# A change to a kernel

A Trainium2 kernel in Tile for eight cores. Each change is traced through the code before it is run; then its result is given, and at the end why.

## The inputs

From the reference program:

~~~python
kernel_name = 'mk_flamingo_gated_d1_seqx_r4_d8b72b'
~~~

The reference program's inputs, by name, type and shape, before any split over the cores:

~~~text
x: bfloat16 [8, 512, 256]
ctx_1024: bfloat16 [8, 1024, 256]
g_xattn: bfloat16 [1]
g_ffn: bfloat16 [1]
L0_xattn_cos: bfloat16 [1024, 32]
L0_xattn_sin: bfloat16 [1024, 32]
L0_xattn_ln_lat_g: bfloat16 [256]
L0_xattn_ln_lat_b: bfloat16 [256]
L0_xattn_ln_ctx_g: bfloat16 [256]
L0_xattn_ln_ctx_b: bfloat16 [256]
L0_xattn_Wq: bfloat16 [256, 1024]
L0_xattn_Wkv: bfloat16 [256, 2048]
L0_xattn_Wo: bfloat16 [1024, 256]
L0_xattn_bo: bfloat16 [256]
L0_ffn_router_w: bfloat16 [64, 256]
L0_ffn_correction_bias: bfloat16 [64]
L0_ffn_up_w: bfloat16 [64, 256, 128]
L0_ffn_down_w: bfloat16 [64, 128, 256]
L0_ffn_shared_up_w: bfloat16 [256, 512]
L0_ffn_shared_down_w: bfloat16 [512, 256]
~~~

## The kernel

This version passes the check below.

~~~python
from contextlib import ExitStack
import concourse.bass as bass
import concourse.tile as tile
from concourse import mybir
from concourse.masks import make_identity
F32 = mybir.dt.float32
BF = mybir.dt.bfloat16
ACT = mybir.ActivationFunctionType
ALU = mybir.AluOpType
AX = mybir.AxisListType
PSUM = bass.MemoryType.PSUM
DRAM = bass.MemoryType.DRAM
CLIP = 11.0
E_LO = 2.789468092868925e-10
R_MAX_BITS = 0x49742400
EPS = 1e-5
def input_shard_spec():
    b = ("core_a", "core_b", "hbm")
    return {"x": (b, None, None), "ctx_1024": (b, None, None)}
def run(tc, ins, outs, safe, fxp):
    nc = tc.nc
    V, S, G, T, SY = nc.vector, nc.scalar, nc.gpsimd, nc.tensor, nc.sync
    out = outs[0]
    def after(ins_, dep):
        tc.add_manual_dep(ins_.ins, dep.ins.name,
                          mybir.DependencyInfo(mybir.DependencyClass.Sync, mybir.DependencyReason.DATA),
                          reason="pace the load")
    es = ExitStack()
    con = es.enter_context(tc.tile_pool(name="con", bufs=1))
    pp = es.enter_context(tc.tile_pool(name="pp", bufs=2, space=PSUM))
    dr = es.enter_context(tc.tile_pool(name="dr", bufs=1, space=DRAM))
    eb = ExitStack()
    pb = eb.enter_context(tc.tile_pool(name="pb", bufs=1, side="right"))
    wb = eb.enter_context(tc.tile_pool(name="wb", bufs=2, side="right"))
    ea = ExitStack()
    pa = ea.enter_context(tc.tile_pool(name="pa", bufs=1))
    wa = ea.enter_context(tc.tile_pool(name="wa", bufs=2))
    idf = con.tile([128, 128], F32, name="idf")
    idb = con.tile([128, 128], BF, name="idb")
    make_identity(nc, idf[:])
    G.tensor_copy(idb[:], idf[:])
    mhalf = con.tile([128, 4], F32, name="mhalf")
    V.memset(mhalf[:], -0.5)
    warm = con.tile([128, 2], F32, name="warm")
    S.activation(warm[:], mhalf[:, 0:2], ACT.Exp)
    kT = pb.tile([128, 8, 1024], BF, name="kT")
    zw = kT[:, 0, 0:512]
    V.memset(zw, 0.0)
    sgn = con.tile([128, 1], F32, name="sgn")
    for r in range(4):
        V.memset(sgn[r * 32:(r + 1) * 32, :], -1.0 if r % 2 == 0 else 1.0)
    ctx = pa.tile([128, 8, 256], BF, name="ctx")
    x = pa.tile([128, 4, 256], BF, name="x")
    wkv = pa.tile([128, 2, 2048], BF, name="wkv")
    wq = pb.tile([128, 2, 1024], BF, name="wq")
    wo = con.tile([128, 8, 256], BF, name="wo")
    cs = pa.tile([128, 2, 8, 32], BF, name="cs")
    lnp = pa.tile([128, 4, 2], BF, name="lnp")
    gts = con.tile([128, 2], BF, name="gts")
    bo = pa.tile([128, 256], BF, name="bo")
    rw = con.tile([64, 256], BF, name="rw")
    cbias = con.tile([128, 64], BF, name="cbias")
    upw = con.tile([128, 64, 2, 128], BF, name="upw")
    dnw = con.tile([128, 64, 256], BF, name="dnw")
    suw = con.tile([128, 2, 512], BF, name="suw")
    sdw = con.tile([128, 4, 256], BF, name="sdw")
    cin = ins["ctx_1024"][0, :, :].rearrange("(p i) d -> p i d", i=8)
    for c in range(4):
        SY.dma_start(out=ctx[:, 2 * c:2 * c + 2, :], in_=cin[:, 2 * c:2 * c + 2, :])
    S.dma_start(out=cs[:, 0], in_=ins["L0_xattn_cos"][:, :].rearrange("(p i) d -> p i d", i=8))
    S.dma_start(out=cs[:, 1], in_=ins["L0_xattn_sin"][:, :].rearrange("(p i) d -> p i d", i=8))
    S.dma_start(out=x[:], in_=ins["x"][0, :, :].rearrange("(p i) d -> p i d", i=4))
    for j, nm in enumerate(("ln_ctx_g", "ln_ctx_b", "ln_lat_g", "ln_lat_b")):
        G.dma_start(out=lnp[:, j, :], in_=ins["L0_xattn_" + nm][:].rearrange("(p h) -> p h", h=2))
    wkvv = ins["L0_xattn_Wkv"][:, :].rearrange("(p h) c -> p h c", h=2)
    wqv = ins["L0_xattn_Wq"][:, :].rearrange("(p h) c -> p h c", h=2)
    SY.dma_start(out=wkv[:, :, 0:512], in_=wkvv[:, :, 0:512])
    SY.dma_start(out=wq[:, :, 0:512], in_=wqv[:, :, 0:512])
    SY.dma_start(out=wkv[:, :, 1024:1536], in_=wkvv[:, :, 1024:1536])
    SY.dma_start(out=wkv[:, :, 512:1024], in_=wkvv[:, :, 512:1024])
    SY.dma_start(out=wkv[:, :, 1536:2048], in_=wkvv[:, :, 1536:2048])
    SY.dma_start(out=wq[:, :, 512:1024], in_=wqv[:, :, 512:1024])
    SY.dma_start(out=gts[:, 0:1], in_=ins["g_xattn"][None, :].to_broadcast([128, 1]))
    SY.dma_start(out=gts[:, 1:2], in_=ins["g_ffn"][None, :].to_broadcast([128, 1]))
    SY.dma_start(out=bo[:], in_=ins["L0_xattn_bo"][None, :].to_broadcast([128, 256]))
    def late_loads():
        SY.dma_start(out=cbias[:], in_=ins["L0_ffn_correction_bias"][None, :].to_broadcast([128, 64]))
        SY.dma_start(out=rw[:], in_=ins["L0_ffn_router_w"][:, :])
        SY.dma_start(out=wo[:], in_=ins["L0_xattn_Wo"][:, :].rearrange("(k p) c -> p k c", p=128))
        SY.dma_start(out=suw[:], in_=ins["L0_ffn_shared_up_w"][:, :].rearrange("(p h) c -> p h c", h=2))
        SY.dma_start(out=sdw[:], in_=ins["L0_ffn_shared_down_w"][:, :].rearrange("(k p) c -> p k c", p=128))
    def load_experts(c, dep):
        e0 = c * 8
        a = G.dma_start(out=upw[:, e0:e0 + 8],
                        in_=ins["L0_ffn_up_w"][e0:e0 + 8].rearrange("e (p h) c -> p e h c", h=2))
        b = G.dma_start(out=dnw[:, e0:e0 + 8], in_=ins["L0_ffn_down_w"][e0:e0 + 8].rearrange("e p c -> p e c"))
        after(a, dep)
        after(b, dep)
    from concourse.mybir import EngineType as ET
    es.enter_context(tc.manual_schedule(engines={ET.PE, ET.Activation, ET.DVE}))
    def ln_stats(pool, src, tiles, nm):
        n = len(tiles)
        st = pool.tile([128, n, 6], F32, name=nm + "st")
        mv = pool.tile([128, n, 2], F32, name=nm + "mv")
        for k, i in enumerate(tiles):
            V.bn_stats(st[:, k, :], src[:, i, :])
        for k in range(n):
            V.bn_aggr(mv[:, k, :], st[:, k, :])
        return mv
    ln32 = pa.tile([128, 4, 2], F32, name="ln32")
    chat = pa.tile([128, 8, 256], BF, name="chat")
    ctxT = pa.tile([128, 2, 1024], BF, name="ctxT")
    latT = pb.tile([128, 2, 512], BF, name="latT")
    cs4 = pa.tile([128, 2, 8, 4, 32], BF, name="cs4")
    for c in range(2):
        S.copy(cs4[:, c], cs[:, c].unsqueeze(2).to_broadcast([128, 8, 4, 32]))
    csT = pa.tile([128, 2, 1024], BF, name="csT")
    def cs_half(c, half):
        pt = pp.tile([128, 512], BF, name="pt", tag="gen")
        for i in range(4):
            T.transpose(pt[:, i * 128:(i + 1) * 128], cs4[:, c, half * 4 + i].rearrange("p r d -> p (r d)"), idb[:])
        S.copy(csT[:, c, half * 512:(half + 1) * 512], pt[:])
    csp = {}
    def cs_tr(half):
        pt = csp[half] = pp.tile([128, 512], BF, name="ptc", tag="sc")
        for i in range(4):
            T.transpose(pt[:, i * 128:(i + 1) * 128], cs4[:, 1, half * 4 + i].rearrange("p r d -> p (r d)"), idb[:])
    def cs_ev(half):
        V.tensor_scalar(csT[:, 1, half * 512:(half + 1) * 512], csp[half][:], sgn[:, 0:1], None, ALU.mult)
    lst = {}
    def stats(q):
        mv = ln_stats(pa, ctx, (2 * q, 2 * q + 1), f"c{q}")
        ve = pa.tile([128, 2], F32, name=f"cve{q}")
        V.tensor_scalar(ve[:], mv[:, :, 1], EPS, None, ALU.add)
        rs = pa.tile([128, 2], F32, name=f"crs{q}")
        G.tensor_tensor(rs[:], ve[:], mhalf[:, 0:2], ALU.pow)
        lst[q] = (mv, rs)
    def hat(q):
        mv, rs = lst[q]
        for k in range(2):
            i = 2 * q + k
            V.tensor_scalar(chat[:, i, :], ctx[:, i, :], mv[:, k, 0:1], rs[:, k:k + 1], ALU.subtract, ALU.mult)
    def ctx_tr(q):
        pt = pp.tile([128, 2, 256], BF, name="pt", tag="gen")
        for h in range(2):
            for k in range(2):
                T.transpose(pt[:, h, k * 128:(k + 1) * 128], chat[:, 2 * q + k, h::2], idb[:])
        for h in range(2):
            S.activation(ctxT[:, h, q * 256:(q + 1) * 256], pt[:, h, :], ACT.Identity,
                         bias=ln32[:, 1, h:h + 1], scale=ln32[:, 0, h:h + 1])
    xst = {}
    def x_stats():
        mv = ln_stats(pa, x, range(4), "x")
        ve = pa.tile([128, 4], F32, name="xve")
        V.tensor_scalar(ve[:], mv[:, :, 1], 1.0 + EPS, EPS * EPS, ALU.mult, ALU.add)
        rs = pa.tile([128, 4], F32, name="xrs")
        G.tensor_tensor(rs[:], ve[:], mhalf[:], ALU.pow)
        xst[0] = (mv, rs)
    xhat = pa.tile([128, 4, 256], BF, name="xhat")
    def x_hat():
        mv, rs = xst[0]
        for i in range(4):
            V.tensor_scalar(xhat[:, i, :], x[:, i, :], mv[:, i, 0:1], rs[:, i:i + 1], ALU.subtract, ALU.mult)
    def lat_half(h):
        pt = pp.tile([128, 512], BF, name="ptl", tag="sc")
        for i in range(4):
            T.transpose(pt[:, i * 128:(i + 1) * 128], xhat[:, i, h::2], idb[:])
        if h == 0:
            S.activation(latT[:, h, :], pt[:], ACT.Identity, bias=ln32[:, 3, h:h + 1], scale=ln32[:, 2, h:h + 1])
        else:
            V.tensor_scalar(latT[:, h, :], pt[:], ln32[:, 2, h:h + 1], ln32[:, 3, h:h + 1], ALU.mult, ALU.add)
    th = con.tile([128, 2], F32, name="th")
    vv = pb.tile([128, 8, 16, 65], BF, name="vv")
    G.memset(vv[:, :, :, 64:65], 1.0)
    qT = pb.tile([128, 8, 512], BF, name="qT")
    attnT = [con.tile([128, 8, 256], BF, name=f"attnT{i}") for i in range(2)]
    po_, rot = {}, [0]
    def ptile(nm):
        rot[0] += 1
        if not po_ and rot[0] % 3 == 0:
            return pp.tile([128, 512], F32, name=nm, tag="y", bufs=1)
        return pp.tile([128, 512], F32, name=nm, tag="gen")
    def vpiece(c, st, act=False):
        pv = ptile("pv")
        for h in range(2):
            T.matmul(pv[:], ctxT[:, h, st * 128:(st + 1) * 128], wkv[:, h, 1024 + c * 512:1024 + (c + 1) * 512],
                     start=(h == 0), stop=(h == 1))
        dst = vv[:, st, c * 8:(c + 1) * 8, 0:64]
        s_ = pv[:].rearrange("p (a b) -> p a b", b=64)
        if act or st % 2 == 0:
            S.copy(dst, s_)
        else:
            V.tensor_copy(dst, s_)
    krs = {}
    def kpiece(p, c):
        if c == 0:
            krs[p] = wa.tile([128, 1024], BF, name="kr")
        kr = krs[p]
        pk = ptile("pk")
        for h in range(2):
            T.matmul(pk[:], wkv[:, h, p * 128:(p + 1) * 128], ctxT[:, h, c * 512:(c + 1) * 512],
                     start=(h == 0), stop=(h == 1))
        S.copy(kr[:, c * 512:(c + 1) * 512], pk[:])
        if c == 1:
            ks = wa.tile([128, 1024], BF, name="ks")
            krs[p] = (kr, ks)
            for b in range(4):
                o = b ^ 1
                (SY if b % 2 == 0 else G).dma_start(out=ks[b * 32:(b + 1) * 32, :], in_=kr[o * 32:(o + 1) * 32, :])
    def qpiece(p, hf):
        pq = ptile("pq") if hf == 0 else pp.tile([128, 512], F32, name="pq", tag="gen")
        n0 = hf * 256
        for h in range(2):
            T.matmul(pq[:, 0:256], wq[:, h, p * 128:(p + 1) * 128], latT[:, h, n0:n0 + 256], start=(h == 0), stop=(h == 1))
        V.tensor_copy(qT[:, p, n0:n0 + 256], pq[:, 0:256])
    def rope1(p):
        t1 = wa.tile([128, 1024], BF, name="t1")
        dep = V.tensor_tensor(t1[:], krs[p][0][:], csT[:, 0, :], ALU.mult)
        if p >= 3:
            load_experts(p - 3, dep)
        krs[p] = (t1, krs[p][1])
    def rope2(p):
        t1, ks = krs[p]
        t2 = wa.tile([128, 1024], BF, name="t2")
        V.tensor_tensor(t2[:], ks[:], csT[:, 1, :], ALU.mult)
        krs[p] = (t1, t2)
    def rope3(p):
        t1, t2 = krs.pop(p)
        V.tensor_tensor(kT[:, p, :], t1[:], t2[:], ALU.add)
    rcs = con.tile([128, 2, 8, 2, 2, 1], F32, name="rcs")
    sc_, pe_, pc_, av_, at_ = {}, {}, {}, {}, {}
    def dec(g):
        return g // 32, (g // 4) % 8, g % 4
    def qk(g):
        hf, p, u = dec(g)
        sc = pp.tile([128, 2, 2, 256], F32, name="sc", tag="sc")
        for s2 in range(2):
            st = 2 * u + s2
            for hh in range(2):
                a = hh * 64
                T.matmul(sc[:, hh, s2, :], kT[a:a + 64, p, st * 128:(st + 1) * 128],
                         qT[a:a + 64, p, hf * 256:hf * 256 + 256], start=True, stop=True)
        sc_[g] = sc
    def expo(g):
        sc = sc_.pop(g)
        pe = wb.tile([128, 2, 2, 256], BF, name="pe", bufs=3)
        S.activation(pe[:], sc[:], ACT.Exp, bias=-CLIP, scale=0.125)
        pe_[g] = pe
    def clip(g):
        pc = wb.tile([128, 2, 2, 256], BF, name="pc", bufs=4)
        V.tensor_scalar(pc[:], pe_.pop(g)[:], 1.0, E_LO, ALU.min, ALU.max)
        pc_[g] = pc
    def avm(g):
        hf, p, u = dec(g)
        if u == 0:
            av_[0] = pp.tile([128, 2, 2, 65], F32, name="av", tag="av", bufs=1)
        av, pc = av_[0], pc_.pop(g)
        for s2 in range(2):
            for hh in range(2):
                for nt in range(2):
                    T.matmul(av[:, hh, nt, :], pc[:, hh, s2, nt * 128:(nt + 1) * 128],
                             vv[:, 2 * u + s2, 2 * p + hh, :], start=(u + s2 + hh + nt == 0),
                             stop=(u == 3 and s2 == 1), skip_group_check=True)
        if u == 3:
            rc = rcs[:, hf, p]
            V.reciprocal(rc, av[:, :, :, 64:65])
            attn = wb.tile([128, 2, 2, 64], BF, name="attn")
            V.tensor_tensor(attn[:].rearrange("p n h d -> p h n d"), av[:, :, :, 0:64],
                            rc.to_broadcast([128, 2, 2, 64]), ALU.mult)
            at_[g] = attn
    def fin(g):
        hf, p, u = dec(g)
        attn = at_.pop(g)
        pt = pp.tile([128, 256], BF, name="pta", tag="gen")
        for nt in range(2):
            T.transpose(pt[:, nt * 128:(nt + 1) * 128], attn[:, nt].rearrange("p h d -> p (h d)"), idb[:])
        V.tensor_copy(attnT[hf][:, p, :], pt[:])
    def wo_acc(hf, p):
        if p == 0:
            po_[hf] = pp.tile([128, 2, 256], F32, name="po", tag="y", bufs=1)
        for nt in range(2):
            T.matmul(po_[hf][:, nt, :], attnT[hf][:, p, nt * 128:(nt + 1) * 128], wo[:, p, :],
                     start=(p + nt == 0), stop=(p == 7), skip_group_check=True)
    def exact(hf):
        for p in range(8):
            attn = wb.tile([128, 2, 2, 64], BF, name="attn")
            for hh in range(2):
                a = hh * 64
                for nt in range(2):
                    n0 = hf * 256 + nt * 128
                    sc = pp.tile([128, 2, 512], F32, name="sc", tag="sc")
                    for c in range(2):
                        T.matmul(sc[:, c, :], qT[a:a + 64, p, n0:n0 + 128], kT[a:a + 64, p, c * 512:(c + 1) * 512],
                                 start=True, stop=True)
                    sc1 = sc[:].rearrange("p a b -> p (a b)")
                    cl = wb.tile([128, 1024], F32, name="cl", bufs=1)
                    V.tensor_scalar(cl[:], sc1, 8.0 * CLIP, -8.0 * CLIP, ALU.min, ALU.max)
                    nm = wb.tile([128, 1], F32, name="nm")
                    V.tensor_reduce(nm[:], cl[:], AX.X, ALU.max)
                    V.tensor_scalar(nm[:], nm[:], -0.125, None, ALU.mult)
                    pe = wb.tile([128, 1024], BF, name="pe")
                    S.activation(pe[:], cl[:], ACT.Exp, bias=nm[:, 0:1], scale=0.125)
                    pt = pp.tile([128, 1024], BF, name="pt", tag="gen")
                    for st in range(8):
                        T.transpose(pt[:, st * 128:(st + 1) * 128], pe[:, st * 128:(st + 1) * 128], idb[:])
                    pc = wb.tile([128, 1024], BF, name="pc")
                    V.tensor_copy(pc[:], pt[:])
                    av = pp.tile([128, 65], F32, name="av", tag="av", bufs=1)
                    for st in range(8):
                        T.matmul(av[:], pc[:, st * 128:(st + 1) * 128], vv[:, st, 2 * p + hh, :],
                                 start=(st == 0), stop=(st == 7))
                    rr = wb.tile([128, 1], F32, name="rr")
                    V.reciprocal(rr[:], av[:, 64:65])
                    V.tensor_scalar(attn[:, nt, hh, :], av[:, 0:64], rr[:, 0:1], None, ALU.mult)
            at_[hf * 32 + p * 4] = attn
            fin(hf * 32 + p * 4)
            wo_acc(hf, p)
    def spin(n):
        pz = pp.tile([128, 512], F32, name="pz", tag="av", bufs=1)
        for _ in range(n):
            T.matmul(pz[:], zw[:, 0:128], zw, start=True, stop=True)
    spin(9)
    S.copy(ln32[:, 0:2], lnp[:, 0:2])
    stats(0)
    stats(1)
    hat(0)
    ctx_tr(0)
    cs_half(0, 0)
    spin(1)
    stats(2)
    hat(1)
    ctx_tr(1)
    cs_half(0, 1)
    stats(3)
    hat(2)
    cs_tr(0)
    ctx_tr(2)
    hat(3)
    cs_tr(1)
    ctx_tr(3)
    kpiece(0, 0)
    x_stats()
    S.copy(ln32[:, 2:4], lnp[:, 2:4])
    cs_ev(0)
    cs_ev(1)
    kpiece(0, 1)
    vpiece(0, 0, True)
    vpiece(0, 1, True)
    vpiece(0, 2, True)
    x_hat()
    rope1(0)
    lat_half(0)
    lat_half(1)
    kpiece(1, 0)
    rope2(0)
    qpiece(0, 0)
    kpiece(1, 1)
    rope3(0)
    vpiece(0, 3)
    late_loads()
    S.activation(th[:], gts[:], ACT.Tanh)
    xb = con.tile([128, 4, 256], F32, name="xb")
    def make_xb():
        tbo = pa.tile([128, 256], F32, name="tbo", tag="tbo")
        V.tensor_scalar(tbo[:], bo[:], th[:, 0:1], None, ALU.mult)
        dep = G.tensor_tensor(xb[:], x[:], tbo[:].unsqueeze(1).to_broadcast([128, 4, 256]), ALU.add)
        load_experts(6, dep)
        load_experts(7, dep)
    fills = {}
    def put(slot, *fs):
        fills.setdefault(slot, []).extend(fs)
    lates = {}
    def late(slot, *fs):
        lates.setdefault(slot, []).extend(fs)
    put(0, lambda: vpiece(0, 4))
    late(0, lambda: rope1(1))
    late(1, lambda: rope2(1))
    late(1, lambda: rope3(1))
    put(1, lambda: vpiece(0, 5), lambda: kpiece(2, 0))
    put(2, lambda: kpiece(2, 1), lambda: qpiece(1, 0))
    late(3, lambda: rope1(2))
    late(5, lambda: rope2(2))
    late(5, lambda: rope3(2))
    put(3, lambda: vpiece(0, 6))
    put(4, lambda: vpiece(0, 7))
    put(5, lambda: qpiece(2, 0))
    for p in range(3, 8):
        put(4 * p - 9, lambda p=p: kpiece(p, 0))
        put(4 * p - 8, lambda p=p: kpiece(p, 1))
        put(4 * p - 6, lambda p=p: qpiece(p, 0))
        late(6 if p == 3 else 4 * p - 7, lambda p=p: rope1(p))
        late(4 * p - 5, lambda p=p: rope2(p))
        late(4 * p - 5, lambda p=p: rope3(p))
    for i, s0 in enumerate((6, 9, 10, 13, 14, 17, 18, 21)):
        put(s0, lambda i=i: vpiece(1, i))
    for p in range(8):
        put(28 + 4 * p, lambda p=p: qpiece(p, 1))
    late(27, make_xb)
    rT = con.tile([128, 2, 64], F32, name="rT")
    rwf = pa.tile([64, 256], F32, name="rwf", tag="tbo")
    def make_rT():
        pt = pp.tile([128, 2, 64], F32, name="ptr", tag="gen")
        for h in range(2):
            T.transpose(pt[:, h, :], rwf[:, h::2], idf[0:64, 0:64])
        V.tensor_copy(rT[:], pt[:])
    late(24, lambda: load_experts(5, V.tensor_copy(rwf[:], rw[:])))
    put(26, make_rT)
    x1 = con.tile([128, 4, 256], F32, name="x1")
    xTb = [con.tile([128, 2, 256], BF, name=f"xTb{i}") for i in range(2)]
    cBs = {}
    def trans(hf, pool, pf):
        mv1 = pf.tile([128, 2, 2], F32, name=f"mv1{hf}")
        st1 = pf.tile([128, 2, 6], F32, name=f"st1{hf}")
        vt = pf.tile([128, 2], F32, name=f"vt{hf}")
        frs = pf.tile([128, 2], F32, name=f"frs{hf}")
        def x1_(nt):
            V.scalar_tensor_tensor(x1[:, 2 * hf + nt, :], po_[hf][:, nt, :], th[:, 0:1], xb[:, 2 * hf + nt, :],
                                   ALU.mult, ALU.add)
        def bn_(nt):
            V.bn_stats(st1[:, nt, :], x1[:, 2 * hf + nt, :])
        x1_(0)
        yield
        x1_(1)
        yield
        bn_(0)
        yield
        bn_(1)
        V.bn_aggr(mv1[:, 0, :], st1[:, 0, :])
        V.bn_aggr(mv1[:, 1, :], st1[:, 1, :])
        V.tensor_scalar(vt[:], mv1[:, :, 1], EPS, None, ALU.add)
        G.tensor_tensor(frs[:], vt[:], mhalf[:, 0:2], ALU.pow)
        yield
        yield
        xn = pf.tile([128, 2, 256], F32, name="xn", tag="xn")
        for i in range(2):
            V.tensor_scalar(xn[:, i, :], x1[:, 2 * hf + i, :], mv1[:, i, 0:1], frs[:, i:i + 1],
                            ALU.subtract, ALU.mult)
            yield
        xTf = pf.tile([128, 2, 256], F32, name="xTf", tag="xTf")
        pt = pp.tile([128, 2, 256], F32, name="ptf", tag="gen")
        for h in range(2):
            for i in range(2):
                T.transpose(pt[:, h, i * 128:(i + 1) * 128], xn[:, i, h::2], idf[:])
        yield
        for h in range(2):
            V.tensor_copy(xTf[:, h], pt[:, h])
            yield
        G.tensor_copy(xTb[hf][:], xTf[:])
        plg = pp.tile([128, 2, 64], F32, name="plg", tag="gen")
        for i in range(2):
            for h in range(2):
                T.matmul(plg[:, i, :], xTf[:, h, i * 128:(i + 1) * 128], rT[:, h, :], start=(h == 0), stop=(h == 1))
        tl = lambda n, *sh, dt=F32: pf.tile([128, *sh], dt, name=n, tag="r_" + n)
        sco = tl("sco", 2, 64)
        S.activation(sco[:], plg[:], ACT.Exp, scale=-1.0)
        yield
        sfc = tl("sfc", 2, 64)
        V.tensor_scalar(sco[:], sco[:], 1.0, None, ALU.add)
        yield
        V.reciprocal(sco[:, 0, :], sco[:, 0, :])
        yield
        V.reciprocal(sco[:, 1, :], sco[:, 1, :])
        G.tensor_tensor(sfc[:], sco[:], cbias[:].unsqueeze(1).to_broadcast([128, 2, 64]), ALU.add)
        yield
        a = sfc[:].rearrange("p i (g e) -> p (i g) e", e=8)
        t8 = tl("t8", 16, 8)
        for k in range(16):
            V.max(t8[:, k, :], a[:, k, :])
            if k % 4 == 3:
                yield
        gs = tl("gs", 2, 8)
        V.tensor_tensor(gs[:].rearrange("p i g -> p (i g)"), t8[:, :, 0], t8[:, :, 1], ALU.add)
        g8 = tl("g8", 2, 8)
        for i in range(2):
            V.max(g8[:, i, :], gs[:, i, :])
        gm = tl("gm", 2, 8)
        V.tensor_tensor(gm[:], gs[:], g8[:, :, 3:4].to_broadcast([128, 2, 8]), ALU.is_ge)
        yield
        msk = tl("msk", 2, 64)
        V.tensor_tensor(msk[:].rearrange("p i (g e) -> p (i g) e", e=8), a,
                        gm[:].rearrange("p i g -> p (i g)").unsqueeze(2).to_broadcast([128, 16, 8]), ALU.mult)
        m8, rp = tl("m8", 2, 8), tl("rep", 2, 64)
        for i in range(2):
            V.max(m8[:, i, :], msk[:, i, :])
        yield
        for i in range(2):
            V.match_replace(rp[:, i, :], m8[:, i, :], msk[:, i, :], -1e30)
        w = tl("w", 2, 64)
        V.tensor_tensor(w[:], rp[:], msk[:], ALU.is_lt)
        yield
        V.tensor_tensor(w[:], w[:], sco[:], ALU.mult)
        ws = tl("ws", 2)
        V.tensor_reduce(ws[:], w[:], AX.X, ALU.add)
        yield
        V.tensor_scalar(ws[:], ws[:], 1e-20, 0.4, ALU.add, ALU.mult)
        wr = tl("wr", 2, 1)
        V.reciprocal(wr[:, :, 0], ws[:])
        cmb = tl("cmb", 2, 64, dt=BF)
        V.tensor_tensor(cmb[:], w[:], wr[:].to_broadcast([128, 2, 64]), ALU.mult)
        yield
        yield
        pc = pp.tile([64, 256], BF, name="pcT", tag="gen")
        for i in range(2):
            T.transpose(pc[:, i * 128:(i + 1) * 128], cmb[:, i, :], idb[:])
        yield
        cT = con.tile([64, 256], BF, name="cT")
        V.tensor_copy(cT[:], pc[:])
        cd = dr.tile([64, 256], BF, name=f"cd{hf}")
        SY.dma_start(out=cd[:], in_=cT[:])
        cB = pool.tile([128, 64, 256], BF, name=f"cB{hf}")
        cBs[hf] = cB
        e0 = 0
        for n in (2, 2, 4, 8, 8, 8, 8, 8, 8, 8):
            SY.dma_start(out=cB[:, e0:e0 + n, :], in_=cd[e0:e0 + n, :].unsqueeze(0).to_broadcast([128, n, 256]))
            e0 += n
    NE = 68
    pools = {}
    class Ffn:
        def __init__(self, t0, nt, steps, ytag, lag):
            self.t0, self.nt, self.blocks, self.lag = t0, nt, steps, lag
            self.y, self.ytag = None, ytag
            self.j = 0
            self.hs, self.qs = {}, {}
        def up(self, j):
            bl, tag, pool = self.blocks[j]
            work = pools[pool]
            n, hf, N = len(bl), self.t0 // 2, self.nt * 128
            n0 = (self.t0 % 2) * 128
            sc = pp.tile([128, n, N], F32, name="u", tag=tag)
            for k, b in enumerate(bl):
                for h in range(2):
                    wt = suw[:, h, b * 128:(b + 1) * 128] if b < 4 else upw[:, b - 4, h, :]
                    T.matmul(sc[:, k, :], wt, xTb[hf][:, h, n0:n0 + N], start=(h == 0), stop=(h == 1))
            r = work.tile([128, n, N], BF, name="r")
            S.activation(r[:], sc[:], ACT.Relu)
            if bl[-1] < 4:
                hh = work.tile([128, n, N], BF, name="hh")
                if pool == "f":
                    S.activation(hh[:], r[:], ACT.Square)
                else:
                    V.tensor_tensor(hh[:], r[:], r[:], ALU.mult)
                self.hs[j] = hh
            else:
                q = work.tile([128, n, N], BF, name="q")
                if hf == 0 and pool == "f" and j % 2:
                    S.activation(q[:], r[:], ACT.Square)
                else:
                    V.tensor_tensor(q[:], r[:], r[:], ALU.mult)
                self.qs[j] = q
        def mul(self, j):
            if j not in self.qs:
                return
            bl, tag, pool = self.blocks[j]
            n, hf, N = len(bl), self.t0 // 2, self.nt * 128
            n0 = (self.t0 % 2) * 128
            hh = pools[pool].tile([128, n, N], BF, name="hh")
            V.tensor_tensor(hh[:], self.qs.pop(j)[:], cBs[hf][:, bl[0] - 4:bl[0] - 4 + n, n0:n0 + N], ALU.mult)
            self.hs[j] = hh
        def down(self, j):
            hh = self.hs.pop(j)
            if self.y is None:
                self.y = pp.tile([128, self.nt, 256], F32, name=f"y{self.t0}", tag=self.ytag, bufs=1)
            for k, b in enumerate(self.blocks[j][0]):
                wt = sdw[:, b, :] if b < 4 else dnw[:, b - 4, :]
                for i in range(self.nt):
                    T.matmul(self.y[:, i, :], hh[:, k, i * 128:(i + 1) * 128], wt,
                             start=(b == 0 and i == 0), stop=(b == NE - 1), skip_group_check=True)
        def step(self):
            nj = len(self.blocks)
            j = self.j
            if j >= nj + self.lag:
                return False
            if self.lag > 1 and 1 <= j <= nj:
                self.mul(j - 1)
            if j < nj:
                self.up(j)
            if self.lag == 1 and j < nj:
                self.mul(j)
            if j >= self.lag:
                self.down(j - self.lag)
            self.j += 1
            return True
        def finish(self, flag=False):
            while self.step():
                pass
            t0, nt = self.t0, self.nt
            n = nt * 256
            yo = con.tile([128, n + (2 if flag else 0)], BF, name=f"yo{t0}")
            V.scalar_tensor_tensor(yo[:, 0:n], self.y[:].rearrange("p a b -> p (a b)"), th[:, 1:2],
                                   x1[:, t0:t0 + nt, :].rearrange("p a b -> p (a b)"), ALU.mult, ALU.add)
            if flag:
                V.tensor_reduce(yo[:, n:n + 2], rcs[:].rearrange("p a b c d o -> p a (b c d o)"), AX.X, ALU.max)
            return yo
    def emit(t0, nt, yo):
        n = nt * 256
        w = yo.shape[1]
        ev = pg.tile([128, 8, w], BF, name=f"ev{t0}", tag=f"ev{nt}")
        with tc.collective(replica_groups=[list(range(8))], shared_outs=[ev[:]], sems=1) as cc:
            (recv,) = cc.sems
            inc = cc.remote_dma_broadcast_einops(ev[:], yo[:], remote_sem=recv, repeat="R p f -> S p R f")
            cc.wait_inc(recv, inc, acquire=[ev[:]])
        SY.dma_start(out=out[:, :, :].rearrange("r (p i) d -> p r (i d)", i=4)[:, :, t0 * 256:t0 * 256 + n],
                     in_=ev[:, :, 0:n])
        return ev
    def close():
        eg.close()
        ef.close()
        es.close()
    if safe:
        for s in sorted(set(fills) | set(lates)):
            for f in fills.get(s, []) + lates.get(s, []):
                f()
        ea.close()
        ef = ExitStack()
        pf = ef.enter_context(tc.tile_pool(name="pf", bufs=1, reuse_waits="tile"))
        wf = ef.enter_context(tc.tile_pool(name="wf", bufs=3, reuse_waits="tile"))
        exact(0)
        for _ in trans(0, pf, pf):
            pass
        exact(1)
        eb.close()
        eg = ExitStack()
        pg = eg.enter_context(tc.tile_pool(name="pg", bufs=1, side="right", reuse_waits="tile"))
        wg = eg.enter_context(tc.tile_pool(name="wg", bufs=3, side="right", reuse_waits="tile"))
        pools["g"] = wg
        for _ in trans(1, pg, pf):
            pass
        for t0 in (0, 2):
            f = Ffn(t0, 2, [(list(range(b, b + 4)), "sc", "g") for b in range(0, NE, 4)], "y", 1)
            emit(t0, 2, f.finish())
        close()
        return None
    LAG = 4
    st = {}
    fA = Ffn(0, 2, [([2 * j, 2 * j + 1], "sc", "f") for j in range(34)], "av", 2)
    for g in range(64):
        if g == 34:
            ea.close()
            ef = ExitStack()
            pf = ef.enter_context(tc.tile_pool(name="pf", bufs=1, reuse_waits="tile"))
            wf = ef.enter_context(tc.tile_pool(name="wf", bufs=3, reuse_waits="tile"))
            pools["f"] = wf
            st["t"] = trans(0, pf, pf)
        if g % 2 == 0:
            qk(g)
            qk(g + 1)
        expo(g)
        for f in fills.get(g, ()):
            f()
        if g >= 1:
            clip(g - 1)
        if g % 4 == 1 and g >= 9:
            fin(g - 6)
        if g >= LAG:
            avm(g - LAG)
        if g % 4 == 2 and g >= 10:
            wo_acc(*dec(g - 7)[0:2])
        for f in lates.get(g, ()):
            f()
        if g >= 39:
            next(st["t"], None)
    next(st["t"], None)
    clip(63)
    fA.up(0)
    fA.up(1)
    avm(60)
    fin(59)
    avm(61)
    avm(62)
    avm(63)
    wo_acc(1, 6)
    fA.up(2)
    fin(63)
    fA.down(0)
    wo_acc(1, 7)
    fA.j = 3
    eb.close()
    eg = ExitStack()
    pg = eg.enter_context(tc.tile_pool(name="pg", bufs=1, side="right", reuse_waits="tile"))
    wg = eg.enter_context(tc.tile_pool(name="wg", bufs=3, side="right", reuse_waits="tile"))
    pools["g"] = wg
    for _ in trans(1, pg, pf):
        fA.step()
    bl = [[0, 1, 2, 3]] + [list(range(b, b + 8)) for b in range(4, 60, 8)] + [[60, 61, 62, 63], [64, 65], [66, 67]]
    tags = ["sc"] * 9 + ["gen"] * 2
    f2 = Ffn(2, 1, [(b, "sc", "g") for b in bl[:-3] + [list(range(60, 68))]], "y", 2)
    f3 = Ffn(3, 1, [(b, t, "g") for b, t in zip(bl, tags)], "av", 2)
    def handoff(fa, fb):
        while fa.j < len(fa.blocks):
            fa.step()
        for _ in range(2):
            fa.step()
            fb.mul(fb.j - 1)
            fb.up(fb.j)
            fb.j += 1
    handoff(fA, f2)
    f2.step()
    f2.step()
    evA = emit(0, 2, fA.finish(flag=True))
    handoff(f2, f3)
    f3.step()
    f3.step()
    emit(2, 1, f2.finish())
    fm = con.tile([128, 1], F32, name="fm")
    V.tensor_reduce(fm[:], evA[:, :, 512:514], AX.XY, ALU.max)
    for _ in range(2):
        f3.step()
    pt = pp.tile([1, 128], F32, name="ptg", tag="gen")
    T.transpose(pt[:], fm[:], idf[:])
    f3.step()
    fx = fxp.tile([1, 1], F32, name="fx")
    V.tensor_reduce(fx[:], pt[:], AX.X, ALU.max)
    while f3.j < 9:
        f3.step()
    f3.mul(8)
    f3.up(9)
    f3.up(10)
    f3.mul(9)
    f3.down(7)
    f3.mul(10)
    f3.down(8)
    f3.down(9)
    f3.down(10)
    f3.j = 13
    emit(3, 1, f3.finish())
    close()
    return fx
def kernel(tc, ins, outs):
    nc = tc.nc
    with tc.tile_pool(name="fxp", bufs=1) as fxp:
        fx = run(tc, ins, outs, False, fxp)
        rv = nc.values_load(fx[:].bitcast(mybir.dt.int32), skip_runtime_bounds_check_because="only compared")
        with tc.If(rv >= R_MAX_BITS):
            run(tc, ins, outs, True, fxp)
~~~

## The check

Each version is built for the chip and then run in the instruction-level simulator with its race detector on. The run must end, and the outputs must be finite and agree with the reference within bounds. A version can fail by a data race, a semaphore race, a deadlock, NaN or inf, wrong values, a read of memory that it has not written, or a refusal by the build. The simulator fills memory that was never written with NaN and refuses most reads of bytes that still belong to an earlier tile. Tile gives a tile its slot at its first write; tiles of one tag take their slots in the order in which the code first writes them, while other ready work may be reordered; a deadlock over slots is found when the kernel is built.

## Change 1, to the kernel above

~~~diff
--- before.py
+++ after.py
@@ -149,26 +149,27 @@
             S.activation(ctxT[:, h, q * 256:(q + 1) * 256], pt[:, h, :], ACT.Identity,
                          bias=ln32[:, 1, h:h + 1], scale=ln32[:, 0, h:h + 1])
     xst = {}
-    def x_stats():
-        mv = ln_stats(pa, x, range(4), "x")
-        ve = pa.tile([128, 4], F32, name="xve")
+    def x_stats(q):
+        mv = ln_stats(pa, x, (2 * q, 2 * q + 1), f"x{q}")
+        ve = pa.tile([128, 2], F32, name=f"xve{q}")
         V.tensor_scalar(ve[:], mv[:, :, 1], 1.0 + EPS, EPS * EPS, ALU.mult, ALU.add)
-        rs = pa.tile([128, 4], F32, name="xrs")
-        G.tensor_tensor(rs[:], ve[:], mhalf[:], ALU.pow)
-        xst[0] = (mv, rs)
+        rs = pa.tile([128, 2], F32, name=f"xrs{q}")
+        G.tensor_tensor(rs[:], ve[:], mhalf[:, 0:2], ALU.pow)
+        xst[q] = (mv, rs)
     xhat = pa.tile([128, 4, 256], BF, name="xhat")
-    def x_hat():
-        mv, rs = xst[0]
-        for i in range(4):
-            V.tensor_scalar(xhat[:, i, :], x[:, i, :], mv[:, i, 0:1], rs[:, i:i + 1], ALU.subtract, ALU.mult)
-    def lat_half(h):
-        pt = pp.tile([128, 512], BF, name="ptl", tag="sc")
-        for i in range(4):
-            T.transpose(pt[:, i * 128:(i + 1) * 128], xhat[:, i, h::2], idb[:])
-        if h == 0:
-            S.activation(latT[:, h, :], pt[:], ACT.Identity, bias=ln32[:, 3, h:h + 1], scale=ln32[:, 2, h:h + 1])
-        else:
-            V.tensor_scalar(latT[:, h, :], pt[:], ln32[:, 2, h:h + 1], ln32[:, 3, h:h + 1], ALU.mult, ALU.add)
+    def x_hat(q):
+        mv, rs = xst[q]
+        for k in range(2):
+            i = 2 * q + k
+            V.tensor_scalar(xhat[:, i, :], x[:, i, :], mv[:, k, 0:1], rs[:, k:k + 1], ALU.subtract, ALU.mult)
+    def x_tr(q, tag):
+        pt = pp.tile([128, 2, 256], BF, name="ptl", tag=tag)
+        for h in range(2):
+            for k in range(2):
+                T.transpose(pt[:, h, k * 128:(k + 1) * 128], xhat[:, 2 * q + k, h::2], idb[:])
+        n0 = q * 256
+        S.activation(latT[:, 0, n0:n0 + 256], pt[:, 0, :], ACT.Identity, bias=ln32[:, 3, 0:1], scale=ln32[:, 2, 0:1])
+        V.tensor_scalar(latT[:, 1, n0:n0 + 256], pt[:, 1, :], ln32[:, 2, 1:2], ln32[:, 3, 1:2], ALU.mult, ALU.add)
     th = con.tile([128, 2], F32, name="th")
     vv = pb.tile([128, 8, 16, 65], BF, name="vv")
     G.memset(vv[:, :, :, 64:65], 1.0)
@@ -227,6 +228,13 @@
     def rope3(p):
         t1, t2 = krs.pop(p)
         V.tensor_tensor(kT[:, p, :], t1[:], t2[:], ALU.add)
+    def rope_first():
+        t1, ks = krs.pop(0)
+        t2 = wa.tile([128, 1024], BF, name="t2")
+        for c in range(2):
+            sl = slice(c * 512, (c + 1) * 512)
+            V.tensor_tensor(t2[:, sl], ks[:, sl], csT[:, 1, sl], ALU.mult)
+            V.tensor_tensor(kT[:, 0, sl], t1[:, sl], t2[:, sl], ALU.add)
     rcs = con.tile([128, 2, 8, 2, 2, 1], F32, name="rcs")
     sc_, pe_, pc_, av_, at_ = {}, {}, {}, {}, {}
     def dec(g):
@@ -339,23 +347,21 @@
     cs_tr(1)
     ctx_tr(3)
     kpiece(0, 0)
-    x_stats()
+    x_stats(0)
     S.copy(ln32[:, 2:4], lnp[:, 2:4])
     cs_ev(0)
     cs_ev(1)
     kpiece(0, 1)
+    x_hat(0)
+    x_tr(0, "sc")
     vpiece(0, 0, True)
     vpiece(0, 1, True)
+    rope1(0)
+    qpiece(0, 0)
     vpiece(0, 2, True)
-    x_hat()
-    rope1(0)
-    lat_half(0)
-    lat_half(1)
     kpiece(1, 0)
-    rope2(0)
-    qpiece(0, 0)
     kpiece(1, 1)
-    rope3(0)
+    rope_first()
     vpiece(0, 3)
     late_loads()
     S.activation(th[:], gts[:], ACT.Tanh)
@@ -403,8 +409,11 @@
         for h in range(2):
             T.transpose(pt[:, h, :], rwf[:, h::2], idf[0:64, 0:64])
         V.tensor_copy(rT[:], pt[:])
-    late(24, lambda: load_experts(5, V.tensor_copy(rwf[:], rw[:])))
-    put(26, make_rT)
+    late(25, lambda: load_experts(5, V.tensor_copy(rwf[:], rw[:])))
+    put(30, make_rT)
+    late(22, lambda: x_stats(1))
+    late(24, lambda: x_hat(1))
+    put(26, lambda: x_tr(1, "gen"))
     x1 = con.tile([128, 4, 256], F32, name="x1")
     xTb = [con.tile([128, 2, 256], BF, name=f"xTb{i}") for i in range(2)]
     cBs = {}
~~~

### Trace

1. The hunks, in diff order.
 - `x_stats(q)`, `x_hat(q)`: LN of x is done two row tiles at a time, with `pa` tiles x{q}st, x{q}mv, xve{q}, xrs{q}; `xst[q]` replaces `xst[0]`.
 - `x_tr(q, tag)` replaces `lat_half(h)`: one [128,2,256] BF PSUM tile under tag "sc" or "gen", filling columns q*256..q*256+255 of both halves of `latT`.
 - `rope_first` is new: t2 and `kT[:, 0]` in two column halves, popping `krs[0]`.
 - Prologue: half 0 of x only; `rope1(0)`, `qpiece(0, 0)` and `rope_first()` move.
 - Slots: the `rwf` copy goes from late 24 to late 25 and `make_rT` from put 26 to put 30; new are late 22 `x_stats(1)`, late 24 `x_hat(1)`, put 26 `x_tr(1, "gen")`.

2. Statistics by half. q=0 covers tiles 0,1; q=1 covers 2,3. `ln_stats` gives mv [128,2,2], `ve` and `rs` are [128,2], and `mhalf[:, 0:2]` matches. `x_hat(1)` has i=2,3 with k=0,1, so mv and rs are indexed within 2. The pow operands are all in SBUF, so GpSimd may take them. The names differ by q, so no tag is shared between halves. `rs` and mv are written before `x_hat` reads them. Closed.

3. `x_tr` indices. `pt[:, h, k*128:(k+1)*128]` receives the transpose of `xhat[:, 2*q+k, h::2]`, that is 128 columns of tile 2q+k. Old column i*128+r of `latT[:, h]` was tile i, row r; new column q*256+k*128+r is tile 2q+k, row r. The layout is identical. Bias and scale keep index 3/2 with h, and `ln32[:, 2:4]` is copied before `x_hat(0)`. The tile is 1024 bytes per partition, within one bank. ScalarE and VectorE both read that bank; the Trainium skill's PSUM page calls two engines on one bank and quadrant a collision, reads included. Both reads are of one tile, and Tile serializes a same-bank pair of two engines within a tensor. Closed by that rule.

4. Do all `latT` reads find their columns written? `qpiece(p, 0)` reads columns 0:256, written by `x_tr(0, "sc")` before `qpiece(0, 0)`. `qpiece(p, 1)` reads 256:512 at slots 28+4p, the first being 28; `x_tr(1)` is in fills of 26. `x_stats(1)` at late 22 precedes `x_hat(1)` at late 24, which precedes 26. The safe path runs the same slots sorted. Closed. `pa` is open until `g == 34`, so x, xhat and the new tiles are alive.

5. `rope_first`. `rope1(0)` leaves `krs[0] = (t1, ks)`, with ks set by `kpiece(0, 1)` earlier. For c=0 and 1 the slices are 0:512 and 512:1024 of ks, csT, t1, t2 and kT. `csT[:, 1]` halves come from `cs_ev(0)` and `cs_ev(1)`. Each sum reads the product just written, and Tile tracks the dependency. The pop of key 0 happens once, since `rope2(0)` and `rope3(0)` are gone. `kpiece(1, *)` takes the second of two kr/ks slots. Closed.

6. Tag "sc" in the prologue: ptc(0), ptc(1), then ptl. ptl takes ptc(0)'s slot, released by `cs_ev(0)`, which VectorE meets before `x_hat(0)`. Closed.

7. The moved `rwf`. Two tiles carry one tag in a pool with `bufs=1`:
 `rwf = pa.tile([64, 256], F32, name="rwf", tag="tbo")` and `tbo = pa.tile([128, 256], F32, name="tbo", tag="tbo")`.
 Is the one slot free when `tbo` is first written? Before the change: `rwf` written at late 24, read by `make_rT` in fills of 26, `tbo` written at late 27, so the reader preceded the second writer. After the change: `rwf` is written at late 25, `tbo` at late 27 through `V.tensor_scalar(tbo[:], bo[:], th[:, 0:1], None, ALU.mult)`, and the reader `T.transpose(pt[:, h, :], rwf[:, h::2], idf[0:64, 0:64])` is only in fills of 30. First writes follow code order, so `rwf` holds the slot and the VectorE write of `tbo` must wait for the TensorE transposes of slot 30.

8. Can TensorE reach slot 30's transposes while VectorE stands at late 27? `tc.manual_schedule(engines={ET.PE, ET.Activation, ET.DVE})` names both engines, which is read here as keeping their code order. TensorE's work after late 27 follows.
 - g=28: `qk(28)`, `qk(29)` need `expo(26)` and `expo(27)`. pe has 3 slots; pe 27 needs `clip(24)`, done at g=25. Fine. `qpiece(0, 1)` takes a "gen" tile pq, and its evacuation is `V.tensor_copy(qT[:, p, n0:n0 + 256], pq[:, 0:256])`, on VectorE after `tbo`. `avm(24)` needs `clip(24)`: fine.
 - g=29: `fin(23)`, since 29 % 4 is 1, takes the second "gen" tile pta; the attn tile came from `avm(23)` at g=27, before the lates. Its copy `V.tensor_copy(attnT[hf][:, p, :], pt[:])` is also after `tbo`. `avm(25)` needs `clip(25)` from g=26: fine.
 - g=30: `qk(30)` and `qk(31)` need `expo(28)` and `expo(29)`, whose pe slots need `clip(25)` and `clip(26)`, issued at g=26 and g=27 before the lates. Fine. Then `make_rT` asks for "gen" tile ptr.

9. Count the "gen" slots: `pp` has `bufs=2`, and "gen" carries no override. In order: ptl at 26, pq at 28, pta at 29, ptr at 30. ptr needs pq's slot, which is freed only by the VectorE copy of slot 28. That copy stands behind `tbo` on VectorE, `tbo` waits for the release of `rwf`, and that release waits for the transposes into ptr. The ring is: `tbo` write → `rwf` transposes → pq copy → `tbo` write.

10. Could something break the ring? `rT` has no other writer, and `rwf` has no other slot. If VectorE could pass the two copies ahead of `tbo`, the ring would open; the manual schedule lists DVE, so it does not on this reading. Both copies are on VectorE, not on `nc.any`. In the safe run slots 25, 27, 28, 30 come without `fin`, so ptr would take ptl's slot, already read, and the ring would not close there; but the fast run is always built first.

11. Remaining place: `rT` is first read by `plg` in `trans`, stepped from g=39, well after 30, so the later `make_rT` causes no stale read.

12. Weighing. The LN split, the transposed layout and `rope_first` keep their values and orders. The single fault is the moved reader of `rwf` past the write of `tbo` in a one-slot tag, closed into a cycle by the two "gen" slots. It does not depend on timing, and a deadlock over slots is found when the kernel is built. The forecast is a deadlock; the only doubt is the exact ordering meant by the manual schedule.

Verdict before the run: it deadlocks (chance of passing: 4 in 100).

### Result

The version deadlocked.

~~~text
concourse.bass_interp.DeadlockException: Deadlock detected!
Tile tbo_1112 (needed by I-1113, InstTensorScalarPtr from kernel.py::371) is waiting for a slot of tag 'tbo' (without tag= or offset=, a tile's tag is its name) of pool 'pa' (bufs=1); all of that tag's slots are held by rwf_384.
Tile pe_1172 (needed by I-1173, InstActivation from kernel.py::255) is waiting for a slot of tag 'pe' (without tag= or offset=, a tile's tag is its name) of pool 'wb' (bufs=3); all of that tag's slots are held by pe_1097, pe_1129, pe_1146.
Tile ptr_1174 (needed by I-1175, InstMatmult from kernel.py::410) is waiting for a slot of tag 'gen' of pool 'pp' (bufs=2); all of that tag's slots are held by pq_1131, pta_1150.
If the tiles on a line above must be live at the same time, raise bufs= for their tag or give some of them another tag.
Core 0, ins I-1114, InstTensorTensor from kernel.py::372 deadlocked waiting for instruction I-1113, InstTensorScalarPtr from kernel.py::371 to complete in instruction I-1114
Core 0, ins I-1115, InstDMACopy from kernel.py::94 deadlocked waiting for instruction I-1114, InstTensorTensor from kernel.py::372 to complete in instruction I-1115
Core 0, ins I-1116, InstDMACopy from kernel.py::96 deadlocked waiting for instruction I-1114, InstTensorTensor from kernel.py::372 to complete in instruction I-1116
Core 0, ins I-1117, InstDMACopy from kernel.py::94 deadlocked waiting for instruction I-1114, InstTensorTensor from kernel.py::372 to complete in instruction I-1117
Core 0, ins I-1118, InstDMACopy from kernel.py::96 deadlocked waiting for instruction I-1114, InstTensorTensor from kernel.py::372 to complete in instruction I-1118
Core 0, ins I-1134, InstTensorCopy from kernel.py::216 deadlocked waiting for instruction I-1113, InstTensorScalarPtr from kernel.py::371 to start in instruction I-1134
Core 0, ins I-1136, InstTensorScalarPtr from kernel.py::259 deadlocked waiting for instruction I-1134, InstTensorCopy from kernel.py::216 to start in instruction I-1136
[cut]
~~~

## Trying a fix

Steps 7 to 9 found this ring: tbo_1112 waits for rwf_384, whose transposes into ptr_1174 wait for pq_1131, copied out behind I-1113 on VectorE. The line put(30, make_rT) closed it; pe_1172 stalls behind it. The repair must put the rwf reader before late 27.

~~~diff
--- before.py
+++ after.py
@@ -411,5 +411,5 @@
         V.tensor_copy(rT[:], pt[:])
     late(25, lambda: load_experts(5, V.tensor_copy(rwf[:], rw[:])))
-    put(30, make_rT)
+    put(27, make_rT)
     late(22, lambda: x_stats(1))
     late(24, lambda: x_hat(1))
~~~

Fills of 27 precede lates of 27, so rwf, written at late 25, is read before tbo asks for the slot. In tag gen, ptr takes the slot of the pta of slot 25, already copied out; pq of slot 28 takes that of ptl. The safe run keeps the same order. No new tile is added. What remains is a fault hidden by the deadlock; that seems unlikely. Chance of passing: 90 in 100.

The patched version passed the check.

The run confirms that the deadlock is gone and that nothing it hid fails in the simulator; the patched version was not run on a chip. The patch cures the fault. It gives up one part of the change, the move of `make_rT` to slot 30. The try's "must put the rwf reader before late 27" is too strong: a tag of its own for `rwf` would also remove the wait, if `pa` has room.

## Why change 1 failed

The deciding rule comes from the code: two tiles share tag `tbo` in pool `pa` with `bufs=1`, so the first tile's last reader must be able to run before the second tile's first write. Before the change `make_rT` stood in the fills of slot 26, ahead of `make_xb` at late 27, so the slot was free in time and the transposes waited for no work queued behind `tbo`.

On a chip. The build stops while the instructions are being ordered, so no program exists and nothing reaches a chip.

The trace in hindsight. The forecast was right, and steps 7 to 9 decided it and hold. Step 8 rested on a guess, that `tc.manual_schedule` keeps code order ("which is read here as keeping"); I-1134 waiting for I-1113 to start, and I-1136 for I-1134, bear that out for VectorE. Step 8 stopped at `expo(29)`; the blocked `expo(30)` in the message follows from the same stalled queue. The remark of step 10 that the safe run's ring would not close was not tested by the failing version. The patched version keeps the split LN and `rope_first`, and its pass agrees with the closures of steps 2 to 6.

To carry over. When a change moves a tile's last reader to a later slot, list every tile of the same tag and find, with that tag's `bufs`, whether the tile that takes its slot is first written in the code before that reader. If it is, the build deadlocks where the reader stands behind that write in one engine's kept order, or needs a slot or a value that only work waiting behind that write can give. A reader on another engine that needs nothing from behind the write can still run first.
